# A change to a kernel

A Trainium2 kernel in raw Bass. Each change is traced through the code before it is run; then its result is given, and at the end why.

## The inputs

The reference program's inputs, by name, type and shape:

~~~text
x: float32 [6250, 256]
src: int32 [200000]
dst: int32 [200000]
L0_gnn_w1: float32 [256, 256]
L0_gnn_b1: float32 [256]
L0_gnn_g1: float32 [256]
L0_gnn_bt1: float32 [256]
L0_gnn_wg: float32 [512, 512]
L0_gnn_bg: float32 [512]
L0_gnn_gg: float32 [512]
L0_gnn_btg: float32 [512]
L0_gnn_w2: float32 [256, 512]
L0_gnn_b2: float32 [256]
L0_gnn_g2: float32 [256]
L0_gnn_bt2: float32 [256]
L0_ffn_Wr: float32 [256, 8]
L0_ffn_br: float32 [8]
L0_ffn_W1: float32 [8, 256, 256]
L0_ffn_b1: float32 [8, 256]
L0_ffn_g1: float32 [8, 256]
L0_ffn_be1: float32 [8, 256]
L0_ffn_m1: float32 [8, 256]
L0_ffn_v1: float32 [8, 256]
L0_ffn_W2: float32 [8, 256, 256]
L0_ffn_b2: float32 [8, 256]
L0_ffn_g2: float32 [8, 256]
L0_ffn_be2: float32 [8, 256]
L0_ffn_m2: float32 [8, 256]
L0_ffn_v2: float32 [8, 256]
L0_ffn_Wo: float32 [8, 256, 256]
L0_ffn_bo: float32 [8, 256]
~~~

## The kernel

This version passes the check below. Parts that the changes do not touch are left out, as marked.

~~~python
from contextlib import ExitStack
import numpy as np
import concourse.bass as bass
from concourse import mybir
F32 = mybir.dt.float32
F32R = mybir.dt.float32r
BF16 = mybir.dt.bfloat16
I32 = mybir.dt.int32
ALU = mybir.AluOpType
ACT = mybir.ActivationFunctionType
AXX = mybir.AxisListType.X
P = 128
N = 6250
C = 256
KC = C // P
E = 200000
NE = 8
NT = -(-N // P)
# ... lines 19 to 27 left out
NG = 7
GS = (7, 7, 7, 7, 6, 6, 6)
GO = tuple(sum(GS[:g]) for g in range(NG + 1))
STEPS = GO[NG]
ROUNDS = 34
WIN = ROUNDS * STEPS
NPE = 4
PSLOT = STEPS - NPE
PG = ROUNDS - 2
SLOTS = 7
# ... lines 38 to 40 left out
GM = 4
LASTW = E - (P - 1) * WIN
HR = 32
HCOL = NG * NG
EPS = 1e-5
BN_EPS = 0.001
NEG = -1.0e37
# ... lines 48 to 68 left out
def build(nc, io):
    ctx = ExitStack()
    with ctx:
        plan = Plan(nc)
        spare = []
        def sem(name):
            return spare.pop() if spare else ctx.enter_context(nc.semaphore(name))
# ... lines 76 to 78 left out
        runs = nc.dram_tensor("runs", (N + P * WIN, C), F32, kind="Internal").ap()
        wsp = nc.dram_tensor("wsp", (NE, P, 2 * EW), F32, kind="Internal").ap()
        srcT_d = nc.dram_tensor("srcT_d", (PG, NPE * P), F32, kind="Internal").ap()
        MAT = KC * NP * 4
# ... lines 83 to 85 left out
        ident = plan.at("ident", [P, P], F32, common["ident"])
# ... lines 87 to 90 left out
        def sub(base, *names_sizes):
            at, out = base, {}
            for name, size in names_sizes:
                out[name] = at
                at += -(-size // 64) * 64
                assert at <= plan.top, (name, at, plan.top)
            return out
# ... lines 98 to 120 left out
        ps = ctx.enter_context(nc.psum_tensor("ps", [P, 8, 512], F32))
# ... lines 122 to 164 left out
        places = sub(free0, ("zT", MAT), ("gT", 2 * MAT), ("ring", 0), ("src", WIN * 4), ("pen", WIN * 4), ("oh", SLOTS * NPE * P * 4),
# ... lines 166 to 169 left out
        ring = plan.at("ring", [P, STEPS, C], F32, places["zT"])
# ... lines 171 to 190 left out
        p2 = sub(places["free"], ("lo16", HR * HCOL * 2), ("hi16", HR * HCOL * 2), ("oh_lo", NG * P * 2), ("oh_hi", NG * NT * 2), ("ids", 2 * NPE * P * 4 + 512),
# ... lines 192 to 200 left out
        ones = plan.at("ones", [P, P], F32, p2["ones"])
        cnt = plan.at("cnt", [P, 6, NT], F32, p2["cnt"])
        zr = plan.at("zr", [P, P], BF16, p2["zr"])
        rowi = plan.at("rowi", [1, 2 * P], I32, p2["rowi"])
        rowf = plan.at("rowf", [1, 2 * P], F32, p2["rowf"])
# ... lines 206 to 219 left out
        s_x = [sem(f"s_x{c}") for c in range(NCH)]
        s_vec, s_w1, s_rg, s_rb, s_dst = sem("s_vec"), sem("s_w1"), sem("s_rg"), sem("s_rb"), sem("s_dst")
        s_zero, s_idn, s_w1s, s_wh, s_wl, s_bb, s_sgn = (sem("s_" + k) for k in "zero idn w1s wh wl bb sgn".split())
        s_mv, s_sd, s_rs, s_h0, s_T, s_hi, s_lo = (sem("s_" + k) for k in "mv sd rs h0 T hi lo".split())
        s_Z, s_z, s_xr, s_store = sem("s_Z"), sem("s_z"), sem("s_xr"), sem("s_store")
        s_bnd, s_src = sem("s_bnd"), sem("s_src")
        s_bnv, s_bsd = sem("s_bnv"), sem("s_bsd")
# ... lines 227 to 256 left out
        with nc.Block() as block:
            @block.sync
            def _(sp):
                sp.dma_start(w1r[:], io["w1T"]).then_inc(s_w1, 16)
                sp.dma_start(rowg[:], io["rows"][0:1, :].rearrange("a n -> (a n)").partition_broadcast(P)).then_inc(s_rg, 16)
                sp.dma_start(x_all[:, 0:TPC, :], rows(io["x"], 0, False)).then_inc(s_x[0], 16)
                sp.dma_start(b1r[:], io["rows"][1:2, :].rearrange("a n -> (a n)").partition_broadcast(P)).then_inc(s_rb, 16)
                sp.dma_start(vecs[:, 0:nvec], io["vecs"]).then_inc(s_vec, 16)
                for c in range(1, NCH - 1):
                    sp.dma_start(x_all[:, c * TPC:(c + 1) * TPC, :], rows(io["x"], c, False)).then_inc(s_x[c], 16)
                a = (NCH - 1) * CW
                sp.wait_ge(s_zero, 1)
                sp.dma_start(x_all[:, NT - TPC:NT - 1, :],
                             io["x"][a:a + (TPC - 1) * P, :].rearrange("(t p) n -> p t n", p=P)).then_inc(s_x[NCH - 1], 16)
                sp.dma_start(x_all[0:TAIL, NT - 1, :], io["x"][N - TAIL:N, :]).then_inc(s_x[NCH - 1], 16)
                for c in range(NCH):
                    sp.wait_ge(s_h0, c + 1)
                    if c == 0:
                        sp.wait_ge(s_xr, 1)
                    sp.dma_start(rows(res_d, c, False), x_all[:, c * TPC:(c + 1) * TPC, :]).then_inc(s_store, 16)
                    sp.wait_ge(s_z, c + 1)
                    if c < NCH - 1:
                        sp.dma_start(rows(runs, c, False), z_all(c)).then_inc(s_store, 16)
                    else:
                        sp.dma_start(runs[a:a + (TPC - 1) * P, :].rearrange("(t p) n -> p t n", p=P),
                                     z_all(c)[:, 0:TPC - 1, :]).then_inc(s_store, 16)
                        sp.dma_start(runs[N - TAIL:N, :], z_all(c)[0:TAIL, TPC - 1, :]).then_inc(s_store, 16)
                sp.wait_ge(s_store, 16 * (2 * NCH + 1))
            @block.gpsimd
            def _(pool):
                pool.memset(ident[:], 0.0)
                pool.memset(src_i[:], 0)
                pool.memset(dst_i[:], FAR)
                pool.drain()
                pool.affine_select(out=ident[:], in_=ident[:], compare_op=ALU.not_equal, fill=1.0, base=0,
                                   pattern=[[-1, P]], channel_multiplier=1).then_inc(s_idn, 1)
                pool.wait_ge(s_idn, 1)
                windows(pool, dst_i, io["dst"], s_dst)
                windows(pool, src_i, io["src"], s_src)
                pool.memset(ones[:], 1.0).then_inc(s_idn, 1)
                pool.memset(zr[:], 0.0)
                pool.iota(iota[:], pattern=[[1, P]], base=0, channel_multiplier=0)
                pool.memset(tri[:], 1.0)
                pool.iota(node_i[:], pattern=[[P, NT]], base=0, channel_multiplier=1)
                pool.drain()
                pool.affine_select(out=tri[:], in_=tri[:], compare_op=ALU.is_ge, fill=0.0, base=0,
                                   pattern=[[1, P]], channel_multiplier=-1)
                pool.wait_ge(s_h0, 1)
                pool.tensor_tensor(x_all[:, 0:TPC, :], x_all[:, 0:TPC, :], h0c[:], ALU.add).then_inc(s_xr, 1)
                pool.wait_ge(s_src, 48)
            @block.scalar
            def _(act):
# ... lines 309 to 339 left out
            @block.vector
            def _(dve):
# ... lines 342 to 348 left out
                def norm(c):
# ... lines 350 to 353 left out
                    dve.scalar_tensor_tensor(out=nm1, in0=mv1[:, :, 0], scalar=-1.0, in1=rs1, op0=ALU.mult, op1=ALU.mult)
# ... lines 355 to 359 left out
                def penalties():
                    dve.wait_ge(s_dst, 48)
                    dve.tensor_tensor(pen[:, 1:WIN], dst_i[:, 1:WIN], dst_i[:, 0:WIN - 1], ALU.not_equal)
# ... lines 363 to 365 left out
                    dve.tensor_scalar(pen[:], pen[:], NEG, None, ALU.mult)
                    dve.drain()
                def digits(g):
# ... lines 369 to 373 left out
                    elif g == 1:
# ... lines 375 to 378 left out
                    else:
                        dve.tensor_copy(dig_i[:].bitcast(F32), dst_i[:])
                        dve.drain()
                        dve.tensor_scalar(dig_i[:].bitcast(F32), dig_i[:].bitcast(F32), dst0, None, ALU.is_equal, ALU.add,
# ... lines 383 to 387 left out
                dve.tensor_scalar(rowg[:], rowg[:], 2.0, -1.0, ALU.mult, ALU.add)
                dve.drain()
                dve.wait_ge(s_w1, 16)
                dve.tensor_tensor(w1r[:], w1r[:], rowg[:].unsqueeze(1).to_broadcast([P, KC, C]), ALU.mult)
# ... lines 392 to 399 left out
                dve.tensor_tensor(b1r[:], b1r[:], rowg[:], ALU.mult)
                dve.drain()
                dve.tensor_copy(one2[:], ones[:])
                dve.tensor_copy(b1h[:], b1r[:])
                dve.tensor_scalar(bb[:], b1r[:], ident[:, 0:1], None, ALU.mult)
# ... lines 405 to 416 left out
                dve.tensor_scalar(dv("sgn"), dv("sgn"), 2.0, -1.0, ALU.mult, ALU.add)
                dve.drain()
                dve.tensor_tensor(dv("tmp")[:, 0:2], dv("sgn"), vec("g1"), ALU.mult)
                for c in range(NCH - 2):
# ... lines 421 to 427 left out
                    elif c < 4:
                        digits(c - 1)
            @block.tensor
            def _(pe):
                pe.wait_ge(s_idn, 1)
                def turn(c):
                    pe.wait_ge(s_h0, c + 1)
                    if c:
                        pe.wait_ge(s_lo, c)
                    for t in range(TPC):
                        for k in range(KC):
                            r = pe.transpose(banks(2 * k, 2)[:, t * P:(t + 1) * P], h0_of(c)[:, t, k * P:(k + 1) * P], ident[:])
                    r.then_inc(s_T, 1)
                def mm(c):
                    pe.wait_ge(s_lo, c + 1)
                    if c:
                        pe.wait_ge(s_z, c)
                    for t in range(TPC):
                        o, cols = banks(4, 4)[:, t * C:(t + 1) * C], slice(t * P, (t + 1) * P)
                        pe.matmul(o, one2[:], bb[:], start=True, stop=False)
                        r = three(pe, o, [((h0h[c % 2][:, k, cols], h0l[c % 2][:, k, cols]), (w1h[:, k, :], w1l[:, k, :])) for k in range(KC)],
                                  False, True)
                    r.then_inc(s_Z, 1)
                turn(0)
                turn(1)
                pe.wait_ge(s_wl, 1)
                pe.wait_ge(s_bb, 1)
                for c in range(NCH):
                    mm(c)
                    if c + 2 < NCH:
                        turn(c + 2)
        oh = plan.at("oh", [P, SLOTS, NPE * P], F32R, places["oh"])
        ids = plan.at("ids", [P, 2, NPE * P], F32, p2["ids"])
        srcf = plan.at("srcf", [P, PG * NPE], F32, places["part_hi"] + P * 4)
        part = plan.at("part", [P, PW], F32, places["part"])
        part_hi = plan.at("part_hi", [P, PW], F32R, places["part_hi"])
        srcTs = plan.at("srcTs", [P, P], F32, places["part"])
        accT = plan.at("accT", [P, KC, NPE * P], F32, places["part"] + PW * 4)
        w = sub(places["oh"], ("wa", KC * 512 * 4), ("wb", KC * 512 * 4), ("wah", KC * 512 * 4), ("wal", KC * 512 * 4),
                ("zs0", 2 * KC * CUT * 4), ("zs1", 2 * KC * CUT * 4))
        assert w["zs1"] + 2 * KC * CUT * 4 <= p2["ids"] and 2 * KC * CUT * 4 == 2 * KC * 512 * 4
        war = plan.at("war", [P, KC, 512], F32, w["wa"])
        wbq = plan.at("wbq", [P, KC, 512], F32, w["wb"])
# ... lines 471 to 477 stand in the diff
        rowx = plan.at("rowx", [P, 3, P], F32, w["rowx"])
        fixi = plan.at("fixi", [P, 1], I32, p2["fixi"])
        s_g = [sem(f"s_g{k}") for k in range(NG)]
        s_st = [sem(f"s_st{k}") for k in range(NG)]
        s_ids, s_ch, s_oh, s_cnt = sem("s_ids"), sem("s_ch"), sem("s_oh"), sem("s_cnt")
        s_accS, s_back = sem("s_accS"), sem("s_back")
        s_ohd, s_oha, s_ohf, s_ab, s_pe, s_acc0, s_idp = sem("s_ohd"), sem("s_oha"), sem("s_ohf"), sem("s_ab"), sem("s_pe"), sem("s_acc0"), sem("s_idp")
# ... lines 485 to 490 stand in the diff
        def run_rows(step, n):
            return runs[N:, :].rearrange("(p w) n -> p (w n)", w=WIN)[:, bass.ds(step * C, n * C)]
        def rounds(body):
            for i in range(PG):
                body(i, i % 2, (i // 2, i % 2) if i < 2 * NE else None)
        def piece_of(n):
            a, w = PIECES[n % 2]
            return n // 2, a, w
        def turned(n):
            return 4 if n < 2 else 2
        def by_pool(i, g):
            return GS[g] - (NPE if g == NG - 1 and 1 <= i <= PG else 0)
        def gathered(i, g):
            return 16 * sum(by_pool(j, g) for j in range(i + 1))
        with nc.Block() as block:
            @block.gpsimd
            def _(pool):
                for i in range(ROUNDS):
                    for g in range(NG):
                        if i:
                            pool.wait_ge(s_st[g], 16 * i)
# ... lines 512 to 520 stand in the diff
                    two = (4, 2)[i % 2]
                    act.wait_ge(s_acc0, i + 1)
                    act.activation(accT[:].rearrange("p k n -> p (k n)"), banks(two, 2), ACT.Copy).then_inc(s_accS, 1)
                def result(i):
                    two = (4, 2)[(i - 1) % 2]
                    act.wait_ge(s_st[NG - 1], 16 * i)
                    act.wait_ge(s_ch, STEPS * i + 1)
                    act.wait_ge(s_back, i)
                    act.activation(ring[:, PSLOT:STEPS, :].rearrange("p s n -> p (s n)"), banks(two, 2), ACT.Copy).then_inc(s_pe, 1)
                def distance(i, h, g, v):
                    wait(act, s_ohf, NT * i + SLOTS * g + v + 1)
                    act.activation(oh[:, v, :], ids[:, bass.ds(h, 1), :].rearrange("p a n -> p (a n)"), ACT.Abs,
                                   bias=nodeneg[:, bass.ds(SLOTS * g + v, 1)]).then_inc(s_ab, 1)
                def one_hot(i, g, j, v):
                    wait(act, s_ab, NA * i + len(BA) * g + j + 1)
                    act.activation(oh[:, v, :], oh[:, v, :].bitcast(F32), ACT.Relu, bias=ones[:, 0:1], scale=-1.0).then_inc(s_oha, 1)
# ... lines 537 to 545 left out
                def numbers(i, h):
                    wait(act, s_ids, 16 * i + 16)
                    act.activation(ps[:, bass.ds(6 + h, 1), :].rearrange("p a n -> p (a n)"),
                                   ids[:, bass.ds(h, 1), :].rearrange("p a n -> p (a n)"), ACT.Copy).then_inc(s_idp, 1)
                def body(i, h, piece):
# ... lines 551 to 553 left out
                    if i < PG - 1:
# ... lines 555 to 563 left out
                    for g in range(3, NG):
# ... lines 565 to 573 left out
                def columns(n, k):
                    act.wait_ge(s_tt, 4 * NCH + KC * n + k + 1)
                    _, _, w = piece_of(n)
# ... lines 577 to 579 left out
                def sums(n, m):
                    c, a, w = piece_of(n)
                    act.wait_ge(s_A, GM * n + m + 1)
                    act.activation(gT[:, c, m, a:a + w], ps[:, 4 + m, 0:w], ACT.Identity, bias=dv("bgx", m)).then_inc(s_aev, 1)
                picks_out(PG - 1)
# ... lines 585 to 588 left out
                result(PG)
# ... lines 590 to 595 left out
                for n in range(NPIECE):
                    for m in range(GM):
                        sums(n, m)
                        if m % 2 and n + 2 < NPIECE:
                            columns(n + 2, m // 2)
            @block.sync
            def _(sp):
# ... lines 603 to 605 left out
                def columns(i, h):
                    sp.dma_start(ids[:, bass.ds(h, 1), :].rearrange("p a n -> p (a n)"),
                                 srcT_d[bass.ds(i, 1), :].rearrange("a n -> (a n)").partition_broadcast(P)).then_inc(s_ids, 16)
                def store(i, g):
                    wait(sp, s_ch, STEPS * i + GO[g + 1])
                    sp.dma_start(run_rows(STEPS * i + GO[g], GS[g]),
                                 ring[:, GO[g]:GO[g + 1], :].rearrange("p s n -> p (s n)")).then_inc(s_st[g], 16)
# ... lines 613 to 620 left out
                def body(i, h, piece):
                    first = isinstance(i, int) and i == 0
                    if not (isinstance(i, int) and i == PG - 1):
# ... lines 624 to 626 left out
                        columns(i + 1, 1 - h)
                    if piece is not None:
                        fetch(i, *piece)
                    for g in range(NG):
                        store(i, g)
                        if g == 4 and piece is not None:
                            keep(i, *piece)
                columns(0, 0)
                with nc.allow_non_contiguous_dma(reason="127 single elements, once"):
                    sp.dma_start(rowi[0:1, 0:P - 1], bass.AP(io["dst"].tensor, WIN - 1, [[0, 1], [WIN, P - 1]])).then_inc(s_row, 16)
                    sp.dma_start(rowi[0:1, P:2 * P - 1], bass.AP(io["dst"].tensor, WIN, [[0, 1], [WIN, P - 1]])).then_inc(s_row, 16)
                rounds(body)
                sp.wait_ge(s_xs, 32 * 2 * NE)
                sp.wait_ge(s_acc0, PG)
# ... lines 641 to 654 stand in the diff
                    if STEPS * i + k:
                        dve.wait_ge(s_ch, STEPS * i + k)
                    before = k - 1 if k else (0 if i == 0 else STEPS - 1)
                    dve.scalar_tensor_tensor(out=ring[:, k, :], in0=ring[:, before, :],
                                             scalar=pen[:, STEPS * i + k:STEPS * i + k + 1], in1=ring[:, k, :],
                                             op0=ALU.add, op1=ALU.max).then_inc(s_ch, 1)
                def one_hot(i, h, g, v):
                    wait(dve, s_ohf, NT * i + SLOTS * g + v + 1)
                    dve.tensor_scalar(oh[:, v, :], ps[:, bass.ds(6 + h, 1), :].rearrange("p a n -> p (a n)"),
                                      nodef[:, SLOTS * g + v:SLOTS * g + v + 1], None, ALU.is_equal).then_inc(s_ohd, 1)
                def low_hots(i, g):
                    wait(dve, s_cnt, NG * i + g + 1)
                    at = HCOL * i + g * NG
                    dve.tensor_tensor(oh_lo[:], lo16[:, bass.ds(at, NG)].unsqueeze(2).to_broadcast([P, NG, P]),
                                      io_lo.unsqueeze(1).to_broadcast([P, NG, P]), ALU.is_equal)
                def high_hots(i, g):
                    at = HCOL * i + g * NG
                    dve.tensor_tensor(oh_hi[:], hi16[:, bass.ds(at, NG)].unsqueeze(2).to_broadcast([P, NG, NT]),
                                      io_hi.unsqueeze(1).to_broadcast([P, NG, NT]), ALU.is_equal).then_inc(s_oh, 1)
                def low(i):
                    wait(dve, s_xh, i + 1)
                    dve.scalar_tensor_tensor(out=part[:], in0=part[:], scalar=1.0, in1=part_hi[:].bitcast(F32),
                                             op0=ALU.mult, op1=ALU.subtract).then_inc(s_xl, 1)
# ... lines 678 to 685 left out
                def body(i, h, piece):
                    first = isinstance(i, int) and i == 0
                    wait(dve, s_idp, i + 1)
                    for g in range(NG):
                        k = GO[g]
                        if first:
                            row_low(g)
                        chain(i, k)
                        one_hot(i, h, g, BD[0])
                        chain(i, k + 1)
                        one_hot(i, h, g, BD[1])
                        chain(i, k + 2)
                        one_hot(i, h, g, BD[2])
                        chain(i, k + 3)
                        low_hots(i, g)
                        chain(i, k + 4)
                        high_hots(i, g)
                        for k in range(GO[g] + 5, GO[g + 1]):
                            chain(i, k)
# ... lines 705 to 708 left out
                dve.tensor_copy(srcf[:].rearrange("p (g s) -> p g s", s=NPE),
                                src_i[:, STEPS:STEPS * (PG + 1)].rearrange("p (g s) -> p g s", s=STEPS)[:, :, PSLOT:STEPS]).then_inc(s_srcf, 1)
# ... lines 711 to 715 left out
                dve.tensor_scalar(nodeneg[:], node_i[:], -1.0, None, ALU.mult)
# ... lines 717 to 723 left out
                count, total, excl, end, has, node = (cnt[:, j, :] for j in range(6))
                for k in range(GO[1]):
                    chain(PG, k)
                dve.wait_ge(s_bgxp, 1)
                dve.tensor_tensor(dv("bgx"), vec("bg"), ps[:, 1, 256:256 + GM], ALU.add).then_inc(s_bgx, 1)
# ... lines 729 to 732 left out
                for k in range(GO[1], GO[1] + 3):
                    chain(PG, k)
                dve.wait_ge(s_wah, 1)
                for k in range(KC):
                    r = dve.scalar_tensor_tensor(out=wal[:, k, :], in0=war[:, k, :], scalar=dv("a1", k), in1=wah[:, k, :].bitcast(F32),
                                                 op0=ALU.mult, op1=ALU.subtract)
# ... lines 739 to 741 left out
                for k in range(GO[1] + 3, GO[3]):
                    chain(PG, k)
# ... lines 744 to 746 left out
                dve.tensor_tensor_scan(excl, total, total, 0.0, ALU.add, ALU.bypass)
# ... lines 748 to 750 left out
                dve.tensor_tensor(end, ps[:, 0, 64:64 + NT], excl, ALU.add)
                dve.drain()
                dve.tensor_scalar(end, end, float(N - 1), None, ALU.add)
# ... lines 754 to 756 left out
                dve.tensor_tensor(end, end, has, ALU.mult)
                dve.drain()
                dve.tensor_tensor(end, end, node, ALU.add)
                dve.drain()
                dve.tensor_copy(pos_i[:], end)
                dve.wait_ge(s_row, 32)
                dve.tensor_copy(rowf[0:1, 0:P - 1], rowi[0:1, 0:P - 1])
                dve.tensor_copy(rowf[0:1, P:2 * P - 1], rowi[0:1, P:2 * P - 1])
                dve.memset(rowf[0:1, P - 1:P], 0.0)
                dve.memset(rowf[0:1, 2 * P - 1:2 * P], 0.0)
                dve.tensor_scalar(has[:, 0:1], node[:, 0:1], float(WIN), float(N - 1), ALU.mult, ALU.add)
                dve.drain()
                dve.tensor_tensor(has[:, 0:1], has[:, 0:1], first_len, ALU.add)
                dve.drain()
                dve.tensor_copy(fixi[:], has[:, 0:1])
                dve.drain()
# ... lines 773 to 780 stand in the diff
                    wait(pe, s_oh, t + 1)
                    for n in range(NG):
                        r = pe.matmul(ps[:, 0, 0:NT], oh_lo[:, n, :], oh_hi[:, n, :], start=False, stop=False, skip_group_check=True)
                    r.then_inc(s_cnt, 1)
                def turn_back(i):
                    two = (4, 2)[i % 2]
                    pe.wait_ge(s_accS, i + 1)
                    for b in range(NPE):
                        for k in range(KC):
                            r = pe.transpose(ps[:, two + b // 2, b % 2 * C + k * P:b % 2 * C + (k + 1) * P],
                                             accT[:, k, b * P:(b + 1) * P], ident[:])
                    r.then_inc(s_back, 1)
                def picked(i):
                    two = (4, 2)[i % 2]
                    if i >= 2:
                        wait(pe, s_pe, i - 1)
                    for g in range(0, NG):
                        if i == 0:
                            wait(pe, s_zl, g + 1)
                        counts(NG * i + g)
                        for v in range(SLOTS):
# ... lines 802 to 805 left out
                            for k in range(KC):
                                cols = slice(k * P, (k + 1) * P)
                                pe.matmul(ps[:, two + k, :], z_hi(g)[:, v, cols], oh[:, v, :], start=g == 0 and v == 0, stop=False,
                                          skip_group_check=True)
                                r = pe.matmul(ps[:, two + k, :], z_lo(g)[:, v, cols], oh[:, v, :], start=False,
# ... lines 811 to 818 left out
                pe.transpose(ps[:, 6, 0:P], srcf[:], ident[:]).then_inc(s_srcT, 1)
                pe.matmul(ps[:, 0, 0:NT], zr[:], zr[:, 0:NT], start=True, stop=False, skip_group_check=True)
                pe.sem_inc(s_ohf, SLOTS)
                for c in range(NCH):
                    for m in range(KC):
                        for j, (a, w) in enumerate(PIECES):
# ... lines 825 to 827 left out
                            for t in range(w // P):
                                r = pe.transpose(ps[:, 2 + j, t * P:(t + 1) * P],
                                                 z_all(c)[:, a // P + t, m * P:(m + 1) * P], ident[:])
                            r.then_inc(s_tt, 1)
                for i in range(PG):
                    picked(i)
                counts(NG * HR)
                turn_back(PG - 1)
                pe.matmul(ps[:, 0, 0:NT], zr[:], zr[:, 0:NT], start=False, stop=True, skip_group_check=True).then_inc(s_c1, 1)
                def columns(n, k):
                    c, a, w = piece_of(n)
                    if n == 2 and k == 0:
                        pe.wait_ge(s_pe, PG)
                    if n or k:
                        pe.wait_ge(s_tev, KC * n + k)
                    for b, part_of in enumerate((z_hi(c), z_lo(c))):
                        for t in range(w // P):
                            r = pe.transpose(ps[:, turned(n) + b, t * P:(t + 1) * P],
                                             part_of[:, a // P + t, k * P:(k + 1) * P].bitcast(F32), ident[:])
                    r.then_inc(s_tt, 1)
                def sums(n, m):
                    _, _, w = piece_of(n)
                    if n:
                        pe.wait_ge(s_aev, GM * (n - 1) + m + 1)
# ... lines 852 to 857 left out
                columns(0, 0)
                columns(0, 1)
                pe.wait_ge(s_wa, 32)
                for m in range(GM):
                    for k in range(KC):
                        r = pe.matmul(ps[:, 1, 256 + m:257 + m], war[:, k, m * P:(m + 1) * P], dv("c1", k), start=k == 0, stop=k == KC - 1)
                r.then_inc(s_bgxp, 1)
                columns(1, 0)
                columns(1, 1)
                pe.wait_ge(s_c2, 1)
                pe.matmul(ps[:, 0, 64:64 + NT], tri[:], cnt[:, 0, :], start=True, stop=True)
                pe.matmul(ps[:, 0, 128:128 + NT], ones[:], cnt[:, 0, :], start=True, stop=True).then_inc(s_c3, 1)
                pe.wait_ge(s_wal, 1)
                pe.wait_ge(s_tev, 2 * KC)
# ... lines 872 to 924 stand in the diff
        wbl = plan.at("wbl", [P, KC, 512], F32R, q["wbl"])
        gm = plan.at("gm", [P, NT, C], F32, places["zT"])
        mh = plan.at("mh", [P, 2, KC, CW], F32R, q["mh"])
        ml = plan.at("ml", [P, 2, KC, CW], F32R, q["ml"])
        w2r = plan.at("w2r", [P, GM, C], F32, q["w2r"])
        wbr = plan.at("wbr", [P, KC, 512], F32, q["wbr"])
        w2h = plan.at("w2h", [P, GM, C], F32R, q["w2h"])
        w2l = plan.at("w2l", [P, GM, C], F32R, q["w2l"])
        s_wb, s_wbh, s_wbl, s_w2, s_w2h, s_w2l = sem("s_wb"), sem("s_wbh"), sem("s_wbl"), sem("s_w2"), sem("s_w2h"), sem("s_w2l")
        s_gm = [sem(f"s_gm{t}") for t in range(TPC)]
        s_T3, s_mh, s_ml, s_G, s_gev = (sem("s3_" + k) for k in "T mh ml G gev".split())
        with nc.Block() as block:
            @block.sync
            def _(sp):
                sp.dma_start(wbr[:], io["wgT"][:, KC:2 * KC, :]).then_inc(s_wb, 16)
                sp.dma_start(w2r[:], io["w2T"]).then_inc(s_w2, 16)
                sp.wait_ge(s_wb, 16)
                sp.wait_ge(s_w2, 16)
            @block.gpsimd
            def _(pool):
                for c in range(NCH):
                    if c >= 2:
                        pool.wait_ge(s_T3, 2 * (c - 1))
                    for t in range(TPC):
                        if c:
                            pool.wait_ge(s_gm[t], 16 * c)
                        pool.indirect_dma_start(gm[:, c * TPC + t, :], None, runs,
                                                bass.IndirectOffsetOnAxis(ap=pos_i[:, c * TPC + t:c * TPC + t + 1], axis=0)).then_inc(s_gm[t], 16)
            @block.scalar
            def _(act):
                act.wait_ge(s_wb, 16)
                act.activation(wbh[:], wbr[:], ACT.Copy).then_inc(s_wbh, 1)
                act.wait_ge(s_w2, 16)
                act.activation(w2h[:], w2r[:], ACT.Copy).then_inc(s_w2h, 1)
                for c in range(NCH):
                    for b, (a, w) in enumerate(PIECES):
                        act.wait_ge(s_T3, 2 * c + b + 1)
                        for k in range(KC):
                            r = act.activation(mh[:, c % 2, k, a:a + w], psk()[:, k, a:a + w], ACT.Copy, scale=dv("a1", k))
                        r.then_inc(s_mh, 1)
                bn_sqrt(act, GM, s_bnv, s_bsd, 2)
                act.activation(fine[:, 495:496], dv("eps"), ACT.Gelu_apprx_tanh)
            @block.vector
            def _(dve):
# ... lines 969 to 973 left out
                def low(c, b):
                    a, w = PIECES[b]
                    dve.wait_ge(s_mh, 2 * c + b + 1)
                    for k in range(KC):
                        r = dve.scalar_tensor_tensor(out=ml[:, c % 2, k, a:a + w], in0=psk()[:, k, a:a + w], scalar=dv("a1", k),
                                                     in1=mh[:, c % 2, k, a:a + w].bitcast(F32), op0=ALU.mult, op1=ALU.subtract)
                    r.then_inc(s_ml, 1)
                def g_out(c, m):
                    dve.wait_ge(s_G, 2 * (GM * c + m) + 2)
                    gs = gT[:, c, m, :]
                    dve.tensor_tensor(gs, banks(4 + 2 * (m % 2), 2)[:, 0:CW], gs, ALU.add).then_inc(s_gev, 1)
# ... lines 985 to 987 left out
                def finish(c, m):
                    for b, (a, w) in enumerate(PIECES):
                        dve.wait_ge(s_G, 2 * (GM * c + m) + b + 1)
                        gs = gT[:, c, m, a:a + w]
                        r = dve.tensor_tensor(gs, ps[:, 4 + 2 * (m % 2) + b, 0:w], gs, ALU.add)
# ... lines 993 to 1015 left out
                for m in range(GM):
# ... lines 1017 to 1019 left out
                bn_affine(dve, GM, vec("gg"), vec("btg"), dv("ag"), dv("cg"), s_bsd, 2)
            @block.tensor
            def _(pe):
                def turn(c):
                    for t0, t1 in ((0, 4), (4, TPC)):
                        for t in range(t0, t1):
                            pe.wait_ge(s_gm[t], 16 * c + 16)
                            for k in range(KC):
                                r = pe.transpose(banks(2 * k, 2)[:, t * P:(t + 1) * P], gm[:, c * TPC + t, k * P:(k + 1) * P], ident[:])
                        r.then_inc(s_T3, 1)
                def sums(c, m):
                    pe.wait_ge(s_gev, GM * c + m + 1)
                    cols = slice(m * P, (m + 1) * P)
                    for b, (a, w) in enumerate(PIECES):
                        if m == 0:
                            pe.wait_ge(s_ml, 2 * c + b + 1)
                        three(pe, ps[:, 4 + 2 * (m % 2) + b, 0:w],
                              [((wbh[:, k, cols], wbl[:, k, cols]), (mh[:, c % 2, k, a:a + w], ml[:, c % 2, k, a:a + w])) for k in range(KC)],
                              True, True).then_inc(s_G, 1)
                turn(0)
                pe.wait_ge(s_wbl, 1)
                for c in range(NCH):
                    sums(c, 0)
                    sums(c, 1)
                    if c < NCH - 1:
                        turn(c + 1)
                    sums(c, 2)
                    sums(c, 3)
        q = sub(free0, ("oT", MAT), ("gT", 2 * MAT), ("w2h", 4 * C * 4), ("w2l", 4 * C * 4),
                ("u", 2 * 4 * HW * 4), ("uh", 2 * 4 * HW * 4), ("ul", 2 * 4 * HW * 4))
        assert q["gT"] == places["gT"]
        oT = plan.at("oT", [P, KC, NP], F32, q["oT"])
        assert q["w2h"] == places["ring"]
        u = plan.at("u", [P, 2, GM, HW], F32, q["u"])
        uh = plan.at("uh", [P, 2, GM, HW], F32R, q["uh"])
        ul = plan.at("ul", [P, 2, GM, HW], F32R, q["ul"])
        s_u, s_up, s_uh, s_ul, s_O, s_oev, s_uk, s_ulk = (sem("s4_" + k) for k in "u up uh ul O oev uk ulk".split())
        NH = 2 * NCH
        with nc.Block() as block:
            @block.sync
            def _(sp):
                for s in HEAD_ONLY:
                    sp.sem_clear(s)
            @block.scalar
            def _(act):
                def gelu(n, k):
                    c, j = n // 2, n % 2
                    return act.activation(u[:, j, k, :], gT[:, c, k, j * HW:(j + 1) * HW], ACT.Gelu_apprx_tanh,
                                          bias=dv("cg", k), scale=dv("ag", k))
                for k in range(GM):
                    gelu(0, k).then_inc(s_uk, 1)
                for n in range(1, NH):
                    act.wait_ge(s_ul, n + 1)
                    for k in range(GM):
                        r = gelu(n, k)
                    r.then_inc(s_u, 1)
                    act.drain()
                    act.wait_ge(s_O, n + 1)
                    act.activation(uh[:, n % 2, 0:2, :], u[:, n % 2, 0:2, :], ACT.Copy).then_inc(s_uh, 1)
                bn_sqrt(act, KC, s_bnv, s_bsd, 3)
            @block.gpsimd
            def _(pool):
                for n in range(1, NH):
                    pool.wait_ge(s_u, n)
                    pool.wait_ge(s_O, n + 1)
                    pool.tensor_copy(uh[:, n % 2, 2:GM, :], u[:, n % 2, 2:GM, :]).then_inc(s_up, 1)
            @block.vector
            def _(dve):
# ... lines 1088 to 1094 left out
                def o_out(n, last=False):
                    j = n % 2
                    dve.wait_ge(s_O, n + 3)
                    for m in range(KC):
                        r = dve.tensor_scalar(oT[:, m, n * HW:(n + 1) * HW], ps[:, 2 * j + m, 0:HW], vec("b2", m), None, ALU.add)
# ... lines 1100 to 1104 left out
                for k in range(GM):
# ... lines 1106 to 1118 left out
            def _(pe):
                pe.sem_inc(s_O, 2)
                for k in range(GM):
                    pe.wait_ge(s_ulk, k + 1)
                    for m in range(KC):
                        cols = slice(m * P, (m + 1) * P)
                        r = three(pe, ps[:, m, 0:HW], [((w2h[:, k, cols], w2l[:, k, cols]), (uh[:, 0, k, :], ul[:, 0, k, :]))],
                                  k == 0, k == GM - 1)
                r.then_inc(s_O, 1)
                for n in range(1, NH):
                    j = n % 2
                    pe.wait_ge(s_ul, n + 3)
                    pe.wait_ge(s_oev, n + 1)
                    for m in range(KC):
                        cols = slice(m * P, (m + 1) * P)
                        r = three(pe, ps[:, 2 * j + m, 0:HW],
                                  [((w2h[:, k, cols], w2l[:, k, cols]), (uh[:, j, k, :], ul[:, j, k, :])) for k in range(GM)], True, True)
                    r.then_inc(s_O, 1)
# ... lines 1137 to 1163 left out
        s_wr, s_z, s_v, s_V, s_x1, s_mv2, s_sd2, s_hn, s_N, s_nh, s_nl, s_L, s_lg, s_LT, s_lc, s_sub, s_exp, s_w = (
            sem("s5_" + k) for k in "wr z v V x1 mv2 sd2 hn N nh nl L lg LT lc sub exp w".split())
        s_sh, s_sl, s_wT, s_wTs, s_B, s_y0, s_wrh, s_wrl, s_bos, s_bol, s_bo, s_fsd, s_fs = (
            sem("s5_" + k) for k in "sh sl wT wTs B y0 wrh wrl bos bol bo fsd fs".split())
        s_mm, s_ev, s_hl6, s_acc, s_l3, s_outx = (sem("s6_" + k) for k in "mm ev hl acc l3 outx".split())
        s_res = [sem(f"s5_res{k}") for k in range(3)]
        s_rx = [ctx.enter_context(nc.semaphore(f"s5_rx{k}")) for k in range(3)]
        s_fw = [sem(f"s6_fw{k}") for k in range(3)]
        s_out = [sem(f"s6_out{k}") for k in range(3)]
# ... lines 1173 to 1180 left out
        with nc.Block() as block:
            @block.sync
            def _(sp):
# ... lines 1184 to 1219 left out
            def _(pool):
                pool.memset(bo[:], 0.0).then_inc(s_z, 1)
                pool.memset(stack[:].bitcast(F32), 0.0).then_inc(s_z, 1)
                for c in range(1, NCH):
                    pool.wait_ge(s_res[c % 3], 16 * (c // 3 + 1))
                    if c < NCH - 1:
                        pool.dma_start(y[:, c % 3, :, :], rows(io["x"], c, False), accum_op=ALU.add).then_inc(s_rx[c % 3], 16)
                    else:
                        a = c * CW
                        pool.dma_start(y[:, c % 3, 0:TPC - 1, :], io["x"][a:a + (TPC - 1) * P, :].rearrange("(t p) n -> p t n", p=P),
                                       accum_op=ALU.add).then_inc(s_rx[c % 3], 16)
                        pool.dma_start(y[0:TAIL, c % 3, TPC - 1, :], io["x"][N - TAIL:N, :], accum_op=ALU.add).then_inc(s_rx[c % 3], 16)
# ... lines 1232 to 1234 left out
            def _(act):
# ... lines 1236 to 1313 left out
            def _(dve):
                def x_one(c, h):
# ... lines 1316 to 1323 left out
                    dve.tensor_tensor(yh, cols67((t1 - t0) * C), yh, ALU.add).then_inc(s_x1, 1)
# ... lines 1325 to 1354 left out
                def softmax(c):
# ... lines 1356 to 1360 left out
                    dve.tensor_tensor(w3(c), w3(c), mx[:, 1, :].unsqueeze(2).to_broadcast([P, TPC, NE]), ALU.mult).then_inc(s_w, 1)
# ... lines 1362 to 1366 left out
                def bias_in(c, h):
# ... lines 1368 to 1371 left out
                    dve.tensor_tensor(yh, cols67((t1 - t0) * C), yh, ALU.add).then_inc(s_y0, 1)
# ... lines 1373 to 1376 left out
                def weighted(n, i):
                    c, e = divmod(n, NE)
                    dve.wait_ge(s_l3, n * NPAIR + i + 1)
                    for t in range(*PAIRS[i]):
                        yt = y[:, c % 3, t, :]
                        dve.scalar_tensor_tensor(out=yt, in0=ps[:, 4 + i % 2, (t % 2) * C:(t % 2 + 1) * C],
                                                 scalar=wv[:, c % 2, t * NE + e:t * NE + e + 1], in1=yt,
                                                 op0=ALU.mult, op1=ALU.add).then_inc(s_acc, 1)
# ... lines 1385 to 1450 left out
            def _(pe):
# ... lines 1452 to 1605 left out
~~~

## The check

Each version is built for the chip and then run in the instruction-level simulator with its race detector on. The run must end, and the outputs must be finite and agree with the reference within bounds. A version can fail by a data race, a semaphore race, a deadlock, NaN or inf, wrong values, a read of memory that it has not written, or a refusal by the build. The simulator fills memory that was never written with NaN and refuses most reads of bytes that still belong to an earlier tile.

## Change 1, to the kernel above

~~~diff
--- before.py
+++ after.py
@@ -471,7 +471,8 @@
         wah = plan.at("wah", [P, KC, 512], F32R, w["wah"])
         wal = plan.at("wal", [P, KC, 512], F32R, w["wal"])
         zs = [plan.at(f"zs{j}", [P, 2, KC, CUT], F32R, at) for j, at in enumerate((w["zs0"], w["zs1"], w["wa"]))]
-        w = sub(places["oh"], ("tailT", KC * P * 4), ("scan", KC * P * 4), ("fix", C * 4), ("rowx", 3 * P * 4))
+        w = sub(p2["ids"], ("tailT", KC * P * 4), ("scan", KC * P * 4), ("fix", C * 4), ("rowx", 3 * P * 4))
+        assert w["rowx"] + 3 * P * 4 <= p2["cnt"]
         tailT = plan.at("tailT", [P, KC, P], F32, w["tailT"])
         scan = plan.at("scan", [P, KC, P], F32, w["scan"])
         fix = plan.at("fix", [P, C], F32, w["fix"])
@@ -485,6 +486,8 @@
         s_tt, s_tst, s_tev, s_zh, s_zl, s_srcf, s_srcT, s_srcS, s_srcD = sem("s_tt"), sem("s_tst"), sem("s_tev"), sem("s_zh"), sem("s_zl"), sem("s_srcf"), sem("s_srcT"), sem("s_srcS"), sem("s_srcD")
         s_row, s_c1, s_c2, s_c3, s_c4, s_c5, s_c6, s_c7, s_p2d = (sem(f"s_c{k}_") for k in range(9))
         s_wa, s_wd, s_bgx, s_bgxp, s_wah, s_wal, s_A, s_aev = (sem("s2_" + k) for k in "wa wd bgx bgxp wah wal A aev".split())
+        s_fg, s_fx, s_ends = sem("s_fg"), sem("s_fx"), sem("s_ends")
+        s_end = [sem(f"s_end{k}") for k in range(GS[NG - 1])]
         s_part, s_xh, s_xl, s_xs = sem("s_part"), sem("s_xhi"), sem("s_xlo"), sem("s_xst")
         NPIECE = 2 * NCH
         ND, NA = NG * len(BD), NG * len(BA)
@@ -512,9 +515,17 @@
                         for k in range(GO[g], GO[g] + by_pool(i, g)):
                             if (k - GO[g]) % 4 == 0 and STEPS * i + k > LEAD:
                                 pool.wait_ge(s_ch, STEPS * i + k - LEAD)
+                            landed = s_end[k - GO[g]] if i == ROUNDS - 1 and g == NG - 1 else s_g[g]
                             pool.indirect_dma_start(ring[:, k, :], None, runs[0:N, :],
                                                     bass.IndirectOffsetOnAxis(ap=src_i[:, STEPS * i + k:STEPS * i + k + 1], axis=0)
-                                                    ).then_inc(s_g[g], 16)
+                                                    ).then_inc(landed, 16)
+                pool.wait_ge(s_c4, 1)
+                for g in range(NG):
+                    pool.wait_ge(s_st[g], 16 * ROUNDS + (16 if g == NG - 1 else 0))
+                pool.indirect_dma_start(fix[:], None, runs, bass.IndirectOffsetOnAxis(ap=fixi[:], axis=0)).then_inc(s_fg, 16)
+                pool.wait_ge(s_p2d, 1)
+                pool.indirect_dma_start(runs, bass.IndirectOffsetOnAxis(ap=fixi[:], axis=0), fix[:], None).then_inc(s_fx, 16)
+                pool.wait_ge(s_fx, 16)
             @block.scalar
             def _(act):
                 def picks_out(i):
@@ -641,14 +652,20 @@
                 sp.dma_start(war[:], io["wgT"][:, 0:KC, :]).then_inc(s_wa, 16)
                 sp.dma_start(wbq[:], io["wgT"][:, KC:2 * KC, :]).then_inc(s_wa, 16)
                 for i in (PG, PG + 1):
-                    for g in range(NG):
+                    for g in range(NG - (i > PG)):
                         store(i, g)
+                for a, b in ((GO[NG - 1], STEPS - 2), (STEPS - 2, STEPS)):
+                    sp.wait_ge(s_ch, STEPS * (ROUNDS - 1) + b)
+                    sp.dma_start(run_rows(STEPS * (ROUNDS - 1) + a, b - a),
+                                 ring[:, a:b, :].rearrange("p s n -> p (s n)")).then_inc(s_st[NG - 1], 16)
                 for g in range(NG):
-                    sp.wait_ge(s_st[g], 16 * ROUNDS)
+                    sp.wait_ge(s_st[g], 16 * ROUNDS + (16 if g == NG - 1 else 0))
             @block.vector
             def _(dve):
                 def chain(i, k):
-                    if k in GO:
+                    if i == ROUNDS - 1 and k >= GO[NG - 1]:
+                        dve.wait_ge(s_end[k - GO[NG - 1]], 16)
+                    elif k in GO:
                         dve.wait_ge(s_g[GO.index(k)], gathered(i, GO.index(k)))
                     if k == PSLOT and 1 <= i <= PG:
                         dve.wait_ge(s_pe, i)
@@ -773,8 +790,34 @@
                 dve.sem_inc(s_c4, 1)
                 for k in range(GO[3], STEPS):
                     chain(PG, k)
-                for k in range(STEPS):
+                for k in range(GO[NG - 1]):
                     chain(PG + 1, k)
+                dve.wait_ge(s_ends, 1)
+                lastd, firstd = ps[:, 0, 256:256 + P], ps[:, 0, 256 + P:256 + 2 * P]
+                ends, start_pen, take_pen = rowx[:, 0, :], rowx[:, 1, :], rowx[:, 2, :]
+                dve.tensor_copy(ends, lastd)
+                dve.drain()
+                dve.tensor_tensor(start_pen[:, 1:P], ends[:, 1:P], ends[:, 0:P - 1], ALU.not_equal)
+                dve.memset(start_pen[:, 0:1], 1.0)
+                dve.tensor_tensor(take_pen[:, 0:P - 1], ends[:, 0:P - 1], firstd[:, 0:P - 1], ALU.not_equal)
+                dve.memset(take_pen[:, P - 1:P], 0.0)
+                dve.memset(tailT[:, 0, 0:1], NEG)
+                dve.memset(tailT[:, 1, 0:1], NEG)
+                dve.drain()
+                dve.tensor_scalar(rowx[:, 1:3, :], rowx[:, 1:3, :], NEG, None, ALU.mult)
+                dve.drain()
+                for k in range(GO[NG - 1], STEPS):
+                    chain(PG + 1, k)
+                dve.wait_ge(s_c5, 1)
+                for k in range(KC):
+                    dve.tensor_tensor_scan(scan[:, k, 0:P], start_pen, ps[:, 2, k * P:(k + 1) * P], NEG, ALU.add, ALU.max)
+                dve.drain()
+                for k in range(KC):
+                    r = dve.tensor_tensor(tailT[:, k, 1:P], scan[:, k, 0:P - 1], take_pen[:, 0:P - 1], ALU.add)
+                r.then_inc(s_c6, 1)
+                dve.wait_ge(s_c7, 1)
+                dve.wait_ge(s_fg, 16)
+                dve.tensor_tensor(fix[:], ps[:, 3, 0:C], fix[:], ALU.max).then_inc(s_p2d, 1)
             @block.tensor
             def _(pe):
                 def counts(t):
@@ -872,53 +915,20 @@
                 for n in range(NPIECE):
                     if n == 6:
                         pe.wait_ge(s_c4, 1)
-                        pe.matmul(ps[:, 0, 256:256 + 2 * P], ones[0:1, :], rowf[0:1, :], start=True, stop=True)
+                        pe.matmul(ps[:, 0, 256:256 + 2 * P], ones[0:1, :], rowf[0:1, :], start=True, stop=True).then_inc(s_ends, 1)
                     for m in range(GM):
                         sums(n, m)
                         if m % 2 and n + 2 < NPIECE:
                             columns(n + 2, m // 2)
-        s_fg, s_fx = sem("s_fg"), sem("s_fx")
-        with nc.Block() as block:
-            @block.vector
-            def _(dve):
-                lastd, firstd = ps[:, 0, 256:256 + P], ps[:, 0, 256 + P:256 + 2 * P]
-                ends, start_pen, take_pen = rowx[:, 0, :], rowx[:, 1, :], rowx[:, 2, :]
-                dve.tensor_copy(ends, lastd)
-                dve.drain()
-                dve.tensor_tensor(start_pen[:, 1:P], ends[:, 1:P], ends[:, 0:P - 1], ALU.not_equal)
-                dve.memset(start_pen[:, 0:1], 1.0)
-                dve.tensor_tensor(take_pen[:, 0:P - 1], ends[:, 0:P - 1], firstd[:, 0:P - 1], ALU.not_equal)
-                dve.memset(take_pen[:, P - 1:P], 0.0)
-                dve.memset(tailT[:, 0, 0:1], NEG)
-                dve.memset(tailT[:, 1, 0:1], NEG)
-                dve.drain()
-                dve.tensor_scalar(rowx[:, 1:3, :], rowx[:, 1:3, :], NEG, None, ALU.mult)
-                dve.wait_ge(s_c5, 1)
-                dve.drain()
-                for k in range(KC):
-                    dve.tensor_tensor_scan(scan[:, k, 0:P], start_pen, ps[:, 4, k * P:(k + 1) * P], NEG, ALU.add, ALU.max)
-                dve.drain()
-                for k in range(KC):
-                    r = dve.tensor_tensor(tailT[:, k, 1:P], scan[:, k, 0:P - 1], take_pen[:, 0:P - 1], ALU.add)
-                r.then_inc(s_c6, 1)
-                dve.wait_ge(s_c7, 1)
-                dve.wait_ge(s_fg, 16)
-                dve.tensor_tensor(fix[:], ps[:, 5, 0:C], fix[:], ALU.max).then_inc(s_p2d, 1)
-            @block.tensor
-            def _(pe):
-                for k in range(KC):
-                    r = pe.transpose(ps[:, 4, k * P:(k + 1) * P], ring[:, STEPS - 1, k * P:(k + 1) * P], ident[:])
-                r.then_inc(s_c5, 1)
+                        if m == 1 and n == NPIECE - 1:
+                            pe.wait_ge(s_ch, STEPS * ROUNDS)
+                            for k in range(KC):
+                                r = pe.transpose(ps[:, 2, k * P:(k + 1) * P], ring[:, STEPS - 1, k * P:(k + 1) * P], ident[:])
+                            r.then_inc(s_c5, 1)
                 pe.wait_ge(s_c6, 1)
                 for k in range(KC):
-                    r = pe.transpose(ps[:, 5, k * P:(k + 1) * P], tailT[:, k, :], ident[:])
+                    r = pe.transpose(ps[:, 3, k * P:(k + 1) * P], tailT[:, k, :], ident[:])
                 r.then_inc(s_c7, 1)
-            @block.gpsimd
-            def _(pool):
-                pool.indirect_dma_start(fix[:], None, runs, bass.IndirectOffsetOnAxis(ap=fixi[:], axis=0)).then_inc(s_fg, 16)
-                pool.wait_ge(s_p2d, 1)
-                pool.indirect_dma_start(runs, bass.IndirectOffsetOnAxis(ap=fixi[:], axis=0), fix[:], None).then_inc(s_fx, 16)
-                pool.wait_ge(s_fx, 16)
         q = sub(places["ring"], ("w2h", 4 * C * 4), ("w2l", 4 * C * 4), ("wbh", KC * 512 * 4), ("wbl", KC * 512 * 4),
                 ("wbr", KC * 512 * 4), ("w2r", GM * C * 4), ("mh", 2 * KC * CW * 4), ("ml", 2 * KC * CW * 4))
         wbh = plan.at("wbh", [P, KC, 512], F32R, q["wbh"])
~~~

### Trace

1. Hunks in order.
- Layout: `tailT`, `scan`, `fix`, `rowx` move from `places["oh"]` to `p2["ids"]`, with a new assert against `p2["cnt"]`.
- Semaphores: `s_fg`, `s_fx` are made earlier; `s_ends` and six `s_end` are new.
- gpsimd: the gathers of round 33, group 6 signal `s_end[0..5]`; the gather and scatter of `fix` join this block, behind `s_c4` and all `s_st`.
- sync: the last store of group 6 becomes two DMAs; the final wait on `s_st[6]` rises by 16.
- vector: `chain` waits on `s_end` in the last group; the tail work moves in, with bank 4 becoming 2 and bank 5 becoming 3.
- tensor: `s_ends` is signalled at n == 6; the `ring` transposes go after `sums(NPIECE - 1, 1)`, the `tailT` transposes to the end. The separate block and its barriers disappear.

2. Constants: `GO` = 0, 7, 14, 21, 28, 34, 40, 46, so STEPS = 46. ROUNDS = 34, PG = 32, PSLOT = 42. `ROUNDS - 1` equals `PG + 1` = 33. `GS[6]` = 6 gives six `s_end`. `by_pool(33, 6)` is 6, because 33 > PG, so k = 40..45 map to `s_end[0..5]`, one 16 each. The chain waits for 16 on `s_end[k - 40]`: producer and consumer agree, each with one DMA per semaphore. `s_g[6]` is no longer raised in round 33; its last wait is `gathered(32, 6)`, which sums rounds 0..32 only. Closed.

3. Layout in bytes. `tailT` 2·128·4 = 1024, `scan` 1024, `fix` 256·4 = 1024, `rowx` 3·128·4 = 1536, in all 4608. The `ids` entry is 2·4·128·4 + 512 = 4608. All sizes are multiples of 64. The new group ends exactly where the entry ends, so the assert holds if `cnt` follows `ids` in the list. That list continues in lines left out. Whether another tile uses the last 512 bytes (row 2 of `rowx`) is also left out.

4. Do `ids` readers still run? `ids` row 1 (offset 2048..4095) lies under `fix` and half of `rowx`; row 0 under `tailT` and `scan`. Its readers are ACT `distance` and `numbers`, ending in round 31, and its writer is the SP `columns` DMA, whose `s_ids` ACT waits for in `numbers`. `distance` raises `s_ab`, for which `one_hot` waits. After these ACT runs `result(PG)`, raising `s_pe` to 32. DVE `chain(32, 42)` waits `s_pe` ≥ 32, and all `rowx` and `tailT` writes come after `chain(33, 39)`. The `fix` gather waits for the stores of round 33, which wait on the same chain. Closed by `if k == PSLOT and 1 <= i <= PG: dve.wait_ge(s_pe, i)`.

5. `fixi` loses the block barrier. DVE does `tensor_copy(fixi[:], ...)`, `dve.drain()`, and then `dve.sem_inc(s_c4, 1)`; gpsimd waits `s_c4` ≥ 1 before the gather. The drain comes before the increment, which is what the Trainium skill asks of a standalone signal (PSUM page). Closed.

6. Store counts. SP loops i = 32 over 7 groups and i = 33 over 6. `s_st[6]` holds 33·16 = 528 after round 32, then gains 32 for 560. Final waits: 16·34 + 16 = 560. The first DMA covers slots 40..43 after `s_ch` ≥ 1518 + 44 = 1562, the second 44..45 after 1564. Slots and DRAM columns are disjoint and complete. Can an intermediate value fool a wait while the two are in flight? Waits on `s_st[6]` are 16·i up to 528 in the pool loop and up to 512 in `result`; both splits start only after chain 43 of round 33, which needs gathers already past the 528 wait. Nobody waits between 528 and 560. The skill's DMA page warns about shared semaphores; here only the full sum is waited for.

7. Is the read of `runs` ordered? The pool waits 544 for groups 0..5 and 560 for group 6, so every run row has landed. The scatter comes after `s_p2d`, raised by the DVE op that waited `s_fg`. The earlier gathers from `runs[0:N, :]` reached DVE through `s_g` or `s_end`, then `s_ch`, SP and `s_st`. The scatter is waited through `s_fx`, and the next block's gathers follow the block end.

8. Deadlock question: DVE now waits `s_ends` before chains 40..45 of round 33. PE signals at n = 6 after `s_c4`, which DVE raised before chain(PG, 21). PE's progress to n = 6 needs `s_tev`, `s_aev`, `s_wal`, `s_bgxp` work and `s_pe` = 32. ACT's shown waits there are `s_tt`, `s_A` and, for `result(32)`, `s_ch` ≥ 1473 and `s_st[6]` ≥ 512; none needs round 33's chain. DVE has done round 32 before waiting `s_ends`. No cycle there.

9. PE then waits `s_ch` ≥ 46·34 = 1564 at n = NPIECE − 1, m = 1. DVE needs `s_ends` (given at n = 6) and `s_end`. For k = 44 the pool waits `s_ch` ≥ 1562 − LEAD. Per-slot waits let DVE run as far as 43 before that gather, weaker than the old whole-group wait. SP needs only `s_ch`. Then `s_c5`, DVE scan, `s_c6`, PE, `s_c7`, DVE, `s_p2d`, pool: a straight line, with `s_fg` from a pool that needs only `s_c4` and `s_st`. Closed.

10. Bank 2 and 3: who read them last? `turned(n)` is 2 for n ≥ 2, so `columns(NPIECE - 1, 1)` writes banks 2 and 3, and the evacuation raises `s_tev`. The last `columns` is issued at n = NPIECE − 3. `sums(NPIECE - 1, 0)` and `(…, 1)` read the `zs` data those evacuations write, so a wait for that evacuation must precede them; its line would be in 852 to 857, left out. With it, bank 2 is quiet when `ring[:, 45]` is transposed. Remaining `sums` use banks 4 + m = 6 and 7, ACT reads only those. DVE reads bank 2 after `s_c5`, and PE writes bank 3 after `s_c6`. No collision.

11. Bank 0: the matmul into columns 256..511 raises `s_ends`; DVE reads `lastd`, `firstd` later. The printed PE lines after it write banks 2 to 7 only. Earlier DVE reads of bank 0 precede `s_c4`. Closed.

12. New DVE sequence. `ends` is drained before use; the not_equal and memset pieces are disjoint and drained; the scaling by NEG is drained before the chains. `tailT` columns 0 are set there, columns 1..127 before `s_c6`; the transpose reads all 128 written columns. The scan has one PSUM input, bank 2; `fix` has one, bank 3. All operands start at partition 0, so quadrants match. Writers precede readers everywhere, `scan` included, by its drain.

13. Old `oh` space: `rowx` used to overlay `wah`/`wal` neighbours safely only after the barrier; the move removes that overlap while `sums` still read them. Semaphore growth is seven; the total and the contents of `spare` are left out, so no sum can be formed.

14. Weighing. No printed line gives a fault. The riskiest new access is the gather into `fix` over the old `ids` row 1, closed by the `s_st` waits that rest on `s_pe` ≥ 32. The next is the bank 2 transpose, closed by the evacuation wait before the last sums. Residual doubt lies in the last 512 bytes of the `ids` entry and the semaphore supply. A pass is forecast.

Verdict before the run: it passes the check (chance of passing: 82 in 100).

### Result

The version passed the check. It also gave the right result on a Trainium2 chip.

## Why change 1 passed

A near version failed with a semaphore race:

~~~text
SemaphoreRace: DVE (I-16418) waits for semaphore $137 s_g3 >= 3808, which can be met by Pool (I-5965) (incremented it to 3712), Pool (I-5968) (incremented it to 3728), Pool (I-5971) (incremented it to 3744), Pool (I-5974) (incremented it to 3760), Pool (I-5978) (incremented it to 3776), Pool (I-5981) (incremented it to 3792), Pool (I-5984) (incremented it to 3808) and also by Pool (I-5968) (incremented it to 3728), Pool (I-5971) (incremented it to 3744), Pool (I-5974) (incremented it to 3760), Pool (I-5978) (incremented it to 3776), Pool (I-5981) (incremented it to 3792), Pool (I-5984) (incremented it to 3808), Pool (I-6040) (incremented it to 3824): on hardware the wait may pass after eithe [cut]
~~~

From that version to this one (the hunks that bear on the fault; 3 others are left out):

~~~diff
--- before.py
+++ after.py
@@ -488,4 +488,5 @@
         s_wa, s_wd, s_bgx, s_bgxp, s_wah, s_wal, s_A, s_aev = (sem("s2_" + k) for k in "wa wd bgx bgxp wah wal A aev".split())
         s_fg, s_fx, s_ends = sem("s_fg"), sem("s_fx"), sem("s_ends")
+        s_end = [sem(f"s_end{k}") for k in range(GS[NG - 1])]
         s_part, s_xh, s_xl, s_xs = sem("s_part"), sem("s_xhi"), sem("s_xlo"), sem("s_xst")
         NPIECE = 2 * NCH
@@ -515,8 +516,8 @@
                             if (k - GO[g]) % 4 == 0 and STEPS * i + k > LEAD:
                                 pool.wait_ge(s_ch, STEPS * i + k - LEAD)
-                            to = k - GO[g] if i == ROUNDS - 1 and g == NG - 1 else g
+                            landed = s_end[k - GO[g]] if i == ROUNDS - 1 and g == NG - 1 else s_g[g]
                             pool.indirect_dma_start(ring[:, k, :], None, runs[0:N, :],
                                                     bass.IndirectOffsetOnAxis(ap=src_i[:, STEPS * i + k:STEPS * i + k + 1], axis=0)
-                                                    ).then_inc(s_g[to], 16)
+                                                    ).then_inc(landed, 16)
                 pool.wait_ge(s_c4, 1)
                 for g in range(NG):
@@ -664,5 +665,5 @@
                 def chain(i, k):
                     if i == ROUNDS - 1 and k >= GO[NG - 1]:
-                        dve.wait_ge(s_g[k - GO[NG - 1]], gathered(i, k - GO[NG - 1]) + 16)
+                        dve.wait_ge(s_end[k - GO[NG - 1]], 16)
                     elif k in GO:
                         dve.wait_ge(s_g[GO.index(k)], gathered(i, GO.index(k)))
~~~

The easiest place to break was the signalling of the last group's gathers. The change makes DVE wait for slots 40 to 45 of round 33 one at a time, where it waited once for the whole group before, so each gather needs its own signal. This version gives each a new semaphore, `s_end[k - GO[g]]`. One DMA raises it by 16 and `dve.wait_ge(s_end[k - GO[NG - 1]], 16)` takes it, so no other increment can meet that wait.

The near version reused the group semaphores through `s_g[to]`. For k = 43 that is `s_g[3]`, on which DVE still waits for group 3 of round 33: 16·7·34 = 3808. The extra gather takes it to 3824. The message lists I-5965 to I-5984 as one set that meets 3808, and a second set without I-5965 but with I-6040, which by its count of 3824 is the k = 43 gather. DVE could then read a slot of group 3 before its gather has landed.

The deciding rule comes from the message: a wait must not be reachable by different sets of increments. The Trainium skill's page on DMA gives the ground: completion is not FIFO, and two DMAs in flight on one semaphore can fill each other's count. In the passing version `s_g[3]` ends at exactly 3808.

The trace in hindsight. Step 2 decided it: one DMA per `s_end`, each wait at 16. It did not name the group-semaphore race.

Step 4, "half of `rowx`": row 1 of `ids` covers 1024 of 1536 bytes, two thirds.
Step 5, "which is what the Trainium skill asks": the page puts the increment on the drain instruction; here a separate `sem_inc` follows it.
Step 8, "ACT's shown waits there": the list is short, since `result(32)` also waits for `s_back` ≥ 32 and `picks_out` for `s_acc0`; neither needs round 33's chain, so the conclusion stands.
Step 10, "ACT reads only those": ACT may still be evacuating banks 4 and 5; banks 2 and 3 stay free.
Step 13, "`wah`/`wal` neighbours": the old 4608 bytes lay on `wa` (4096) and the first 512 of `wb`, and on `zs[2]`.

Steps 3, 10 and 13 leaned on left-out lines. The pass settles that semaphores sufficed, and shows no fault from the last 512 bytes or the bank 2 evacuation.

To carry over. When per-DMA signals are split out of a group count, check that no extra DMA increments a semaphore whose earlier exact wait may still be pending, unless that increment is ordered after those the wait counts; a separate semaphore per gather keeps each count unambiguous.
